# A change to a kernel

A Trainium2 kernel in raw Bass. Each change is traced through the code before it is run; then its result is given, and at the end why.

## The inputs

From the reference program:

~~~python
kernel_name = 'mk_adaln_ffn_d2_seqx_r2_a3fd0e'
~~~

The reference program's inputs, by name, type and shape:

~~~text
x: float32 [32, 128, 2048]
itok_B_3_7: int32 [32]
itok_B_0_7: int32 [32]
itok_B_2182_4065: int32 [32]
_lenS: int32 [32]
L0_cond_A: float32 [8, 2048, 16]
L0_cond_B: float32 [8, 16, 2048]
L0_ffn_up: float32 [16, 128, 512]
L0_ffn_down: float32 [16, 512, 128]
L0_ffn_perm: int32 [2048]
L1_cond_W_sess: float32 [8, 128, 256]
L1_cond_b_sess: float32 [8, 256]
L1_cond_W2: float32 [256, 128]
L1_cond_b2: float32 [128]
L1_ffn_qweight: int32 [2048, 1536]
L1_ffn_weight_scale: float32 [2048, 1]
L1_ffn_weight_zero_point: float32 [2048, 1]
L1_ffn_bias: float32 [2048]
~~~

## The kernel

This version passes the check below. Parts that the changes do not touch are left out, as marked.

~~~python
from contextlib import ExitStack
import numpy as np
import concourse.bass as bass
from concourse import mybir
F32 = mybir.dt.float32
F32R = mybir.dt.float32r
BF16 = mybir.dt.bfloat16
F16 = mybir.dt.float16
I32 = mybir.dt.int32
ALU = mybir.AluOpType
ACT = mybir.ActivationFunctionType
P = 128
B, C, D = 32, 128, 2048
NA, R = 8, 16
H, M = 16, 512
NS, HID = 8, 256
NK = D // P
GB = 4
GT = GB * C
NG = B // GB
HQ = 4
NQ = H // HQ
MT = M // P
KG = 7 * R
NIT = NQ * NG
STEPS = NIT * HQ
UNROLL = 8
LAST = STEPS // UNROLL
AHEAD = 2
KC = NK // HQ
CREDIT = 1
def earlier(i, k, lag):
    i2, k2 = i + (k - lag) // UNROLL, (k - lag) % UNROLL
    if isinstance(i, int) and not 0 <= i2 < LAST:
        return None
    return i2, k2
def step_loop(engine, body, tail):
    for k in range(UNROLL):
        body(0, k, k // HQ + AHEAD)
    with engine.Fori(1, (NG - AHEAD) // 2) as i:
        for k in range(UNROLL):
            body(i, k, 2 * i + (k // HQ + AHEAD))
    with engine.Fori((NG - AHEAD) // 2, LAST) as i:
        for k in range(UNROLL):
            body(i, k, None)
    for k in range(tail):
        body(LAST, k, None)
def wait(engine, sem, count):
    if not (isinstance(count, int) and count <= 0):
        engine.wait_ge(sem, count)
def build(nc, xT, adown, bdown, up, down, w_sess, b_sess, w2, b2, qw, dense, perm, perm_row,
          adapter, session, chan_len, time_len, ident, expand, rows, out):
    with ExitStack() as top:
        def sem(name):
            return top.enter_context(nc.semaphore(name))
        def sb(ctx, name, shape, dt):
            return ctx.enter_context(nc.sbuf_tensor(name, shape, dt))
        g_dram = nc.dram_tensor("g_parts", [H, 3, R, NA, M], BF16).ap()
        bx_dram = nc.dram_tensor("bx_parts", [NG, P, GT], BF16).ap()
        ws_dram = nc.dram_tensor("ws_parts", [NS * C + 1, 2 * HID], F32).ap()
        y_dram = nc.dram_tensor("y_rows", [NIT, P, HQ, GT], F32).ap()
        x1_dram = nc.dram_tensor("x1_rows", [NG * D, GT], F32).ap()
        ident_sb = sb(top, "ident_sb", [P, P], F32)
        rows_sb = sb(top, "rows_sb", [P, 2], F32)
        perm_sb = sb(top, "perm_sb", [P, NK], I32)
        shift = sb(top, "shift", [P, NK], I32)
        ysum = sb(top, "ysum", [P, STEPS], F32)
        dense_sb = sb(top, "dense_sb", [P, 3, NK], F32)
# ... lines 69 to 76 left out
        b2_sb = sb(st01, "b2_sb", [P, 1], F32)
        w2h = sb(st01, "w2h", [P, 2, P], F32R)
        w2l = sb(st01, "w2l", [P, 2, P], F32R)
        dwt = sb(st01, "dwt", [P, HQ, 2, MT, P], F32R)
        gw = sb(st01, "gw", [P, HQ, NA, M], BF16)
        bxw = sb(st01, "bxw", [P, 2, GT], BF16)
        xt = sb(st01, "xt", [P, 2, HQ, GT], F32)
        psum = top.enter_context(nc.psum_tensor("psum", [P, 8, 512], F32))
        s_small = sem("small_loaded")
        s_tab = sem("tables_ready")
        s_up = sem("up_loaded")
        s_bld = sem("b_loaded")
        s_apg = sem("a_rows_loaded")
        s_acol = sem("a_tiles_picked")
        s_xc = [sem(f"x_chunk_loaded{c}") for c in range(2)]
        s_xcu = sem("x_chunk_used")
        s_draw = sem("down_loaded")
        s_dpart = sem("down_part_made")
        s_gmm = sem("g_product")
        s_ghi = sem("g_high")
        s_gsp = sem("g_split")
        s_gst = sem("g_stored")
        s_bxa = sem("bx_chunk_added")
        s_bxe = sem("bx_copied")
        s_sel = sem("select_ready")
        s_bxs = sem("bx_selected")
        s_bsp = sem("bx_split")
        s_bst = sem("bx_stored")
        s_bst1 = sem("later_bx_stored")
        s_wsp = sem("w_split")
        s_wst = sem("w_stored")
        s_dhi = sem("down_high")
        s_dv = sem("vector_step")
        s_bmid = sem("bx_middle")
        s_tot = sem("y_totals")
        s_ph1 = sem("stage0_done")
        st0 = ExitStack()
        up_sb = sb(st0, "up_sb", [P, 2, M], F32)
        arow = sb(st0, "arow", [P, NK, P], F32)
        acol = sb(st0, "acol", [P, 2, P], F32)
        zrow = sb(st0, "zrow", [1, 2 * HID], F32)
        gpart = sb(st0, "gpart", [P, 3, 2, M], BF16)
        grest = sb(st0, "grest", [P, 2, M], F32)
        cmask = sb(st0, "cmask", [P, B], F32)
        w_row = sb(st0, "w_row", [P, 2, B], F32)
        wraw = sb(st0, "wraw", [P, NS, HID], F32)
        wsp = sb(st0, "wsp", [P, NS, 2, HID], F32R)
        draw0 = sb(st0, "draw0", [P, HQ, MT * P], F32)
        w2raw = sb(st0, "w2raw", [P, 2, P], F32)
        ad_i = sb(st0, "ad_i", [P, B], I32)
        se_i = sb(st0, "se_i", [P, B], I32)
        cl_i = sb(st0, "cl_i", [P, B], I32)
        tl_i = sb(st0, "tl_i", [P, B], I32)
        pr_i = sb(st0, "pr_i", [P, D], I32)
        bs_sb = sb(st0, "bs_sb", [P, 2, NS], F32)
# ... lines 132 to 154 left out
        expand_sb = sb(stb, "expand_sb", [P, P], F32)
# ... lines 156 to 162 left out
        U = [psum[:, 0:2, :], psum[:, 2:4, :]]
        DN, TX, YP, TY = (psum[:, b, :] for b in range(4, 8))
# ... lines 165 to 167 left out
        s_dld = sem("down_parts_ready")
# ... lines 169 to 174 left out
        s_gl = sem("gelu_done")
        s_gs = sem("gelu_split")
# ... lines 177 to 218 left out
        s_acc = sem("dense_product")
        s_t = sem("zero_point_applied")
        s_du = sem("scale_applied")
        s_o = sem("out_ready")
        s_os = [sem(f"out_stored{n}") for n in range(8)]
        block = top.enter_context(nc.Block())
        SMALL = 16 * 14
        def wait_y_used(eng, g, half, k):
            hh = 2 * g + half
            if k >= 4:
                wait(eng, s_yu, hh * (NK - 1) + k - 3)
            elif not (isinstance(hh, int) and hh == 0):
                if k < 3:
                    eng.wait_ge(s_yu, (hh - 1) * (NK - 1) + k + NK - 3)
                else:
                    eng.wait_ge(s_acc, hh * 8)
        def enter_stage1(eng):
            eng.wait_ge(s_ph1, 4)
        @block.sync
        def _(sp):
            for dst, src in ((perm_sb, perm), (ad_i, adapter), (se_i, session), (cl_i, chan_len),
                             (tl_i, time_len), (rows_sb, rows), (ident_sb, ident),
                             (expand_sb, expand), (pr_i, perm_row), (b2_sb, b2)):
                sp.dma_start(dst[:], src[:]).then_inc(s_small, 16)
            sp.dma_start(bs_sb[:].rearrange("p a b -> p (a b)"), b_sess[:]).then_inc(s_small, 16)
            sp.dma_start(dense_sb[:].rearrange("p a b -> p (a b)"), dense[:]).then_inc(s_small, 16)
            sp.dma_start(w2raw[:].rearrange("p a b -> p (a b)"), w2[:]).then_inc(s_small, 16)
            sp.dma_start(wraw[:], w_sess[:].rearrange("(s c) h -> c s h", c=C)).then_inc(s_small, 16)
            sp.dma_start(bcol[:], bdown.rearrange("(k p) r -> p k r", p=P)).then_inc(s_bld, 16)
            def load_chunk(g, c):
                for h in range(2):
                    row = g * D + (c * KC + h * (KC // 2)) * P
                    row = row if isinstance(row, int) else sp.snap(row)
                    wait(sp, s_xcu, 2 * (HQ * g + c) + h - 1)
                    sp.dma_start(xch[:, h, :, :],
                                 xT[bass.ds(row, KC // 2 * P), :].rearrange("(k p) t -> p k t", p=P)).then_inc(s_xc[h], 16)
            def load_up(g):
                g = g if isinstance(g, int) else sp.snap(g)
                wait(sp, s_gmm, g)
                sp.dma_start(up_sb[:].rearrange("p h m -> p (h m)"),
                             up[:, bass.ds(g * 2 * M, 2 * M)]).then_inc(s_up, 16)
            def load_down(q, dst):
                sp.dma_start(dst[:].rearrange("p a m -> p (a m)"),
                             down[:, q * HQ * MT * P:(q + 1) * HQ * MT * P]).then_inc(s_draw, 16)
            load_up(0)
            load_chunk(0, 0)
            load_down(0, draw0)
            for c in range(1, HQ):
                load_chunk(0, c)
            load_up(1)
            for c in range(HQ):
                load_chunk(1, c)
            with sp.Fori(2, H // 2) as g:
                load_up(g)
            def load_bx(g, par, free, stored):
                g = g if isinstance(g, int) else sp.snap(g)
                if not (isinstance(stored, int) and stored == 0):
                    wait(sp, s_bst1, stored)
                    sp.sem_inc(s_sp_seen, 1)
                wait(sp, s_u, free)
                sp.dma_start(bxw[:, par, :],
                             bx_dram[bass.ds(g, 1), :, :].rearrange("o p m -> (o p) m")).then_inc(s_bld1[par], 16)
            for q in range(NQ):
                for hq in range(HQ):
                    h = q * HQ + hq
                    wait(sp, s_u, 2 * (STEPS // NQ * q - HQ + 1 + hq) if q else 0)
                    if h % 2 == 0:
                        sp.wait_ge(s_gst, 48 * (h // 2 + 1))
                    for rep in range(4):
                        parts, lo, n = ((0, 2), 2 * R * rep, 2 * R) if rep < 3 else ((2, 3), 6 * R, R)
                        sp.dma_start(gw[lo:lo + n, hq, :, :].rearrange("p a m -> p (a m)"),
                                     g_dram[h, parts[0]:parts[1], :, :, :].rearrange("x r a m -> (x r) (a m)")).then_inc(s_gld[hq], 16)
                def iteration(j, par):
                    it = NG * q + 2 * j + par
                    ahead = q == 0 and not (isinstance(j, int) and j == NG // 2 - 1)
                    if ahead:
                        for c in range(2):
                            load_chunk(it + AHEAD, c)
                    if not (isinstance(j, int) and it == NIT - 1):
                        last = isinstance(j, int) and j == NG // 2 - 1 and par == 1
                        load_bx((2 * j + par + 1) % NG, 1 - par, 2 * HQ * it, 0 if q or last else 64 * it)
                    if ahead:
                        for c in range(2, HQ):
                            load_chunk(it + AHEAD, c)
                if q == 0:
                    sp.wait_ge(s_bst, 64 * AHEAD)
                    load_bx(0, 0, 0, 0)
                iteration(0, 0)
                iteration(0, 1)
                with sp.Fori(1, NG // 2 - 1) as j:
                    iteration(j, 0)
                    iteration(j, 1)
                if q + 1 < NQ:
                    if q == 0:
                        sp.wait_ge(s_bst1, 64 * (NG - AHEAD))
                    else:
                        sp.wait_ge(s_dld, HQ * (q + 1))
                    load_down(q + 1, draw)
                iteration(NG // 2 - 1, 0)
                iteration(NG // 2 - 1, 1)
            sp.wait_ge(s_ph2, 4)
            def load_half(g, half):
                for k in range(NK):
                    n = k % 4
                    it = g + NG * (k // HQ)
                    it = it if isinstance(it, int) else sp.snap(it)
                    wait(sp, s_ysp, (2 * g + half) * NK + k - 3)
                    sp.dma_start(yr[:, n, :],
                                 y_dram[bass.ds(it, 1), :, k % HQ, :].rearrange("o p t -> (o p) t")).then_inc(s_yld[n], 16)
                    if 6 <= k < 14 and not (isinstance(g, int) and g == 0 and half == 0):
                        load_x1(g, half, k - 6)
            def load_x1(g, half, n):
                row = g * D + (half - 1) * 8 * P + n * P
                row = row if isinstance(row, int) else sp.snap(row)
                if n == 0 and isinstance(g, int):
                    sp.wait_ge(s_qf, NK)
                wait(sp, s_o, (2 * g + half - 1) * 8 + n - 3)
                sp.dma_start(x1r[:, n % 4, :], x1_dram[bass.ds(row, P), :]).then_inc(s_x1l[n % 4], 16)
            load_half(0, 0)
            load_half(0, 1)
# ... lines 339 to 341 left out
            for n in range(8):
                load_x1(NG, 0, n)
            for n in range(8):
                sp.wait_ge(s_os[n], 16 * NG * 2)
        @block.gpsimd
        def _(pool):
            pool.wait_ge(s_small, SMALL)
            for k in range(NK):
                nc.gpsimd.indirect_dma_start(
                    arow[:, k, :], None, adown[:],
                    bass.IndirectOffsetOnAxis(ap=perm_sb[:, k:k + 1], axis=0)).then_inc(s_apg, 16)
            pool.wait_ge(s_apg, 16 * NK)
            pool.wait_ge(s_tab, 1)
            def gather_x(it, par, n):
                nc.gpsimd.tensor_copy(sx_idx[:, par, :], x_idx[:, bass.ds(it, 1), :].rearrange("p o h -> p (o h)")).then_inc(s_idx, 1)
                pool.wait_ge(s_idx, n)
                pool.sem_inc(s_seen, 1)
                for hq in range(HQ):
                    nc.gpsimd.indirect_dma_start(
                        xt[:, par, hq, :], None, xT[:],
                        bass.IndirectOffsetOnAxis(ap=sx_idx[:, par, hq:hq + 1], axis=0)).then_inc(s_xld[par], 16)
            def gather_w(it, par, n):
                nc.gpsimd.tensor_copy(sw_idx[:, par, :], w_idx[:, bass.ds(it, 1), :].rearrange("p o h -> p (o h)")).then_inc(s_idx, 1)
                pool.wait_ge(s_idx, n)
                pool.sem_inc(s_seen, 1)
                for b in range(GB):
                    nc.gpsimd.indirect_dma_start(
                        ws[:, par, b, :, :].rearrange("p x h -> p (x h)").bitcast(F32), None, ws_dram[:],
                        bass.IndirectOffsetOnAxis(ap=sw_idx[:, par, b:b + 1], axis=0)).then_inc(s_wld[par], 16)
            def scatter_x1(it, par, hq):
                pool.wait_ge(s_x1, HQ * it + hq + 1)
                pool.sem_inc(s_seen, 1)
                nc.gpsimd.indirect_dma_start(
                    x1_dram[:], bass.IndirectOffsetOnAxis(ap=sx_idx[:, par, hq:hq + 1], axis=0),
                    xt[:, par, hq, :], None).then_inc(s_x1st[par], 16)
# ... lines 377 to 382 left out
            def down_parts(q, hq):
                pool.wait_ge(s_draw, 16 * (q + 1))
                nc.gpsimd.tensor_copy(dwt[:, hq, 0, :, :].rearrange("p m d -> p (m d)"), draw[:, hq, :]).then_inc(s_dpart, 1)
                pool.wait_ge(s_dpart, (q - 1) * HQ + hq + 1)
                nc.gpsimd.tensor_tensor(dwt[:, hq, 1, :, :].rearrange("p m d -> p (m d)"), draw[:, hq, :],
                                        dwt[:, hq, 0, :, :].rearrange("p m d -> p (m d)").bitcast(F32),
                                        ALU.subtract).then_inc(s_dld, 1)
# ... lines 390 to 403 left out
            def store_bx(g):
                pool.wait_ge(s_bsp, g + 1)
                pool.sem_inc(s_seen, 1)
                for lo, part in ((0, 0), (32, 1), (64, 2), (96, 0)):
                    pool.dma_start(bx_dram[bass.ds(g, 1), lo:lo + 32, :].rearrange("o p t -> (o p) t"),
                                   bxp[lo:lo + 32, part, :]).then_inc(s_bst1, 16)
            for q in range(NQ):
                def pair(j):
                    for par in range(2):
                        it = NG * q + 2 * j + par
                        iteration(it, par, q if isinstance(j, int) and j == NG // 2 - 1 and par == 1 else None)
                        if q == 0 and not (isinstance(j, int) and j == NG // 2 - 1):
                            store_bx(it + AHEAD)
# ... lines 417 to 424 left out
            for k in range(NK):
                wait(pool, s_qf, k - 1)
                nc.gpsimd.indirect_dma_start(
                    qraw[:, k % 2, :], None, qw[:],
                    bass.IndirectOffsetOnAxis(ap=perm_sb[:, k:k + 1], axis=0)).then_inc(s_q[k % 2], 16)
            with pool.Fori(0, 2 * NG) as hh:
                for n in range(8):
                    row = pool.snap(hh * 8 * P + n * P)
                    pool.wait_ge(s_o, hh * 8 + n + 1)
                    pool.sem_inc(s_seen, 1)
                    pool.dma_start(out[bass.ds(row, P), :], dt_[:, n, :]).then_inc(s_os[n], 16)
        @block.tensor
        def _(pe):
            pe.wait_ge(s_bld, 16)
            def weights(g):
                pe.wait_ge(s_up, 16 * g + 16)
                pe.wait_ge(s_acol, g + 1)
                wait(pe, s_gsp, g)
                for n in range(2):
                    mm = nc.tensor.matmul(psum[:, n, :], acol[:, n, :], up_sb[:, n, :], start=True, stop=True)
                mm.then_inc(s_gmm, 1)
            def bx_chunk(g, c):
                n = HQ * g + c
                wait(pe, s_bxa, n)
                for k in range(KC):
                    h = k // (KC // 2)
                    if k % (KC // 2) == 0:
                        pe.wait_ge(s_xc[h], 16 * (n + 1))
                    mm = nc.tensor.matmul(TY, bcol[:, c * KC + k, :], xch[:, h, k % (KC // 2), :],
                                          start=(k == 0), stop=(k == KC - 1))
                    if k % (KC // 2) == KC // 2 - 1:
                        mm.then_inc(s_xcu, 1)
            def bx_select(g):
                pe.wait_ge(s_bxa, HQ * (g + 1))
                pe.wait_ge(s_sel, g + 1)
                for b in range(GB):
                    mm = nc.tensor.matmul(YP[:, b * C:(b + 1) * C], sel[:, b, :],
                                          bx_sb[:, b * C:(b + 1) * C], start=True, stop=True)
                mm.then_inc(s_bxs, 1)
            for g in range(AHEAD):
                weights(g)
                for c in range(HQ):
                    bx_chunk(g, c)
                bx_select(g)
                pe.wait_ge(s_bxe, g + 1)
            with pe.Fori(AHEAD, H // 2) as g:
                weights(g)
            pe.wait_ge(s_gsp, H // 2)
            pe.sem_inc(s_ph1, 1)
            enter_stage1(pe)
            adapters = ad_v[0:1, :, :].rearrange("p i b -> p (i b)")
            chosen = [None] * GB
            def hidden(i, k, part):
                u = U[(k + part) % 2]
                for m in range(2):
                    for b in range(GB):
                        col = (2 * part + m) * P
                        g_tile = gw[0:KG, k % HQ, bass.ds(chosen[b], 1), col:col + P].rearrange("p o m -> p (o m)")
                        mm = nc.tensor.matmul(u[:, m, b * C:(b + 1) * C], g_tile,
                                              bxw[0:KG, k // HQ, b * C:(b + 1) * C], start=True, stop=True)
                mm.then_inc(s_u, 1)
            def step(i, k, group):
                s = UNROLL * i + k
                now, dn, tx = earlier(i, k, 0), earlier(i, k, 1), earlier(i, k, 2)
                m1, m2, ty = earlier(i, k, 6), earlier(i, k, 7), earlier(i, k, 8)
                if now:
# ... lines 491 to 495 left out
                    if k < HQ:
                        pe.wait_ge(s_gld[k], 64 * (i // (NG // 2) + 1))
                    wait(pe, s_gl, 2 * s)
                    hidden(i, k, 0)
                if tx:
# ... lines 501 to 578 left out
            for b in range(B):
                pe.wait_ge(s_sd, b + 2)
                bank = b // GB
                mm = nc.tensor.matmul(psum[:, bank, b % GB * C:(b % GB + 1) * C], ones[:], sdiag[:, b % 2, :],
                                      start=True, stop=True)
                mm.then_inc(s_sm, 1)
            def dense_group(g):
                for half in range(2):
                    for k in range(NK):
                        pe.wait_ge(s_qf, k + 1)
                        pe.wait_ge(s_ysp, g * 2 * NK + half * NK + k + 1)
                        for n in range(8):
                            if k == 0:
                                if half == 0 and isinstance(g, int):
                                    pe.wait_ge(s_se, n + 1)
                                else:
                                    pe.wait_ge(s_t, g * NK + half * 8 + n - 7)
                            col = (half * 8 + n) * P
                            nc.tensor.matmul(psum[:, n, :], q_sb[:, k, col:col + P], yh[:, k % 4, :],
                                             start=(k == 0), stop=False)
                            mm = nc.tensor.matmul(psum[:, n, :], q_sb[:, k, col:col + P], yl[:, k % 4, :],
                                                  start=False, stop=(k == NK - 1))
                            if k == NK - 1:
                                mm.then_inc(s_acc, 1)
                            elif n == 7:
                                mm.then_inc(s_yu, 1)
            dense_group(0)
            with pe.Fori(1, NG) as g:
                dense_group(g)
        @block.scalar
        def _(act):
            act.wait_ge(s_wsp, 1)
            act.dma_start(ws_dram[0:NS * C, :].rearrange("(s c) h -> c s h", c=C),
                          wsp[:].rearrange("p s x h -> p s (x h)").bitcast(F32)).then_inc(s_wst, 16)
            act.dma_start(ws_dram[NS * C:NS * C + 1, :], zrow[:]).then_inc(s_wst, 16)
            def prepare(g):
                act.wait_ge(s_gmm, g + 1)
                wait(act, s_gst, 48 * g)
                nc.scalar.activation(gpart[:, 0, :, :], psum[:, 0:2, :], ACT.Copy).then_inc(s_ghi, 1)
                act.wait_ge(s_gsp, g + 1)
                for part in range(3):
                    act.dma_start(g_dram[bass.ds(2 * g, 2), part, :, :, :].rearrange("h r a m -> (r a) h m"),
                                  gpart[:, part, :, :]).then_inc(s_gst, 16)
            def bx_copy(g):
                act.wait_ge(s_bxs, g + 1)
                nc.scalar.activation(bx_sb[:], YP, ACT.Copy).then_inc(s_bxe, 1)
            for g in range(AHEAD):
                prepare(g)
                if g == 0:
                    act.wait_ge(s_draw, 16)
                    nc.scalar.activation(dwt[:, :, 0, :, :].rearrange("p h m d -> p h (m d)"), draw0[:],
                                         ACT.Copy).then_inc(s_dhi, 1)
                bx_copy(g)
                act.wait_ge(s_bsp, g + 1)
                for lo, part in ((0, 0), (32, 1), (64, 2), (96, 0)):
                    act.dma_start(bx_dram[g, lo:lo + 32, :], bxp[lo:lo + 32, part, :]).then_inc(s_bst, 16)
            with act.Fori(AHEAD, H // 2) as g:
                prepare(g)
            act.wait_ge(s_wst, 32)
            act.wait_ge(s_gst, 48 * (H // 2))
            act.sem_inc(s_ph1, 1)
            enter_stage1(act)
            def gelu(i, k, part):
                s = UNROLL * i + k
                wait(act, s_dn, s - 1)
                nc.scalar.activation(ah[:, k % 2, part, :, :], U[(k + part) % 2], ACT.Gelu)
                wait(act, s_gs, 2 * s - 1 + part)
                nc.scalar.activation(raw[:, part, :, :], U[(k + part) % 2], ACT.Gelu).then_inc(s_gl, 1)
            def step(i, k, group):
                s = UNROLL * i + k
# ... lines 649 to 653 left out
                if tx:
# ... lines 655 to 658 left out
                    dst = xch_[:, tx[1] // HQ, :, tx[1] % HQ * P:(tx[1] % HQ + 1) * P]
                    nc.scalar.activation(dst, TX.rearrange("p (b t) -> p b t", b=GB), ACT.Copy).then_inc(s_xh, 1)
                if now:
                    act.wait_ge(s_u, 2 * s + 2)
                    gelu(i, k, 1)
                if ty:
                    v = UNROLL * ty[0] + ty[1]
                    act.wait_ge(s_ty, v + 1)
                    wait(act, s_yst, 16 * v + CREDIT)
                    nc.scalar.activation(yt[:].rearrange("p a b -> p (a b)"), TY, ACT.Copy).then_inc(s_ye, 1)
                if group is not None and k % HQ == HQ - 1:
                    bx_copy(group)
# ... lines 671 to 697 left out
            def unpack(k):
                act.wait_ge(s_qb, k + 1)
                nc.scalar.activation(q_sb[:, k, :], qraw[:, k % 2, :], ACT.Copy).then_inc(s_qf, 1)
            def y_high(g, half, k):
                act.wait_ge(s_yld[k % 4], 16 * (8 * g + 4 * half + k // 4 + 1))
                wait_y_used(act, g, half, k)
                nc.scalar.activation(yh[:, k % 4, :], yr[:, k % 4, :], ACT.Copy).then_inc(s_yh, 1)
            def scale(g, half):
                for n in range(8):
                    nn = 8 * (1 - half) + n
                    act.wait_ge(s_t, (2 * g + half - 1) * 8 + n + 1)
                    nc.scalar.activation(dt_[:, n, :], dt_[:, n, :], ACT.Identity, bias=dense_sb[:, 2, nn:nn + 1],
                                         scale=dense_sb[:, 0, nn:nn + 1]).then_inc(s_du, 1)
            def half_group(g, half):
                for k in range(3):
                    y_high(g, half, k)
                scale(g, half)
                for k in range(3, NK):
                    y_high(g, half, k)
# ... lines 717 to 727 left out
        def _(dve):
            done = 0
            def own(instruction):
                nonlocal done
                done += 1
                instruction.then_inc(s_dv, 1)
            def after_own():
                dve.wait_ge(s_dv, done)
            dve.wait_ge(s_small, SMALL)
            v = nc.vector
            for g in range(NG):
                own(v.tensor_scalar(x_idx[:, :, :].rearrange("p (q g) h -> p q g h", g=NG)[:, :, g, :],
                                    perm_sb[:].rearrange("p (q h) -> p q h", h=HQ), g * D, None, ALU.add))
            for q in range(NQ):
                own(v.tensor_copy(ad_v[:, q * NG:(q + 1) * NG, :].rearrange("p g b -> p (g b)"), ad_i[:]))
            own(v.tensor_scalar(w_row[:, 0, :], se_i[:], C, rows_sb[:, 0:1], ALU.mult, ALU.add))
# ... lines 744 to 757 left out
            own(v.tensor_tensor(w2l[:], w2raw[:], w2h[:].bitcast(F32), ALU.subtract))
            v.tensor_tensor(wsp[:, :, 1, :], wraw[:], wsp[:, :, 0, :].bitcast(F32), ALU.subtract).then_inc(s_wsp, 1)
            own(v.scalar_tensor_tensor(w_row[:, 1, :], w_row[:, 0, :], float(-NS * C), cmask[:], ALU.add, ALU.mult))
            after_own()
# ... lines 762 to 765 left out
                for x in range(2):
                    own(v.scalar_tensor_tensor(bias_v[:, x, :], seq[:, n, :], bs_sb[:, x, n:n + 1],
                                               bias_v[:, x, :], ALU.mult, ALU.add))
                after_own()
            v.tensor_copy(seq[:, 0, :], seq[:, 1, :]).then_inc(s_tab, 1)
            dve.wait_ge(s_tab, 1)
            dve.wait_ge(s_apg, 16 * NK)
            base = done
            def prepare(g):
                wait(dve, s_gmm, g)
                v.tensor_copy(acol[:], arow[:, bass.ds(2 * g, 2), :]).then_inc(s_acol, 1)
                dve.wait_ge(s_ghi, g + 1)
                v.tensor_tensor(grest[:], psum[:, 0:2, :], gpart[:, 0, :, :], ALU.subtract).then_inc(s_dv, 1)
                dve.wait_ge(s_dv, 2 * g + (base + 1))
                v.tensor_copy(gpart[:, 1, :, :], grest[:]).then_inc(s_dv, 1)
                dve.wait_ge(s_dv, 2 * g + (base + 2))
                v.tensor_tensor(gpart[:, 2, :, :], grest[:], gpart[:, 1, :, :], ALU.subtract).then_inc(s_gsp, 1)
                dve.wait_ge(s_gsp, g + 1)
            def bx_add(g, c):
                n = HQ * g + c
                if c == 0:
                    wait(dve, s_bxs, g)
                    for b in range(GB):
                        a = v.tensor_scalar(sel[:, b, :], expand_sb[:], amask[:, bass.ds(g * GB + b, 1)], None, ALU.mult)
                    a.then_inc(s_sel, 1)
                    wait(dve, s_bsp, g)
                    dve.wait_ge(s_xcu, 2 * n + 2)
                    v.tensor_copy(bx_sb[:], TY).then_inc(s_bxa, 1)
                else:
                    dve.wait_ge(s_bxa, n)
                    dve.wait_ge(s_xcu, 2 * n + 2)
                    v.tensor_tensor(bx_sb[:], bx_sb[:], TY, ALU.add).then_inc(s_bxa, 1)
            def bx_parts(g):
                dve.wait_ge(s_bxe, g + 1)
                if isinstance(g, int) and g <= AHEAD:
                    wait(dve, s_bst, 64 * g)
                else:
                    dve.wait_ge(s_bst1, 64 * (g - AHEAD))
                v.tensor_copy(bxp[:, 0, :], bx_sb[:]).then_inc(s_bmid, 1)
                dve.wait_ge(s_bmid, 3 * g + 1)
                v.tensor_tensor(bx_sb[:], bx_sb[:], bxp[:, 0, :], ALU.subtract).then_inc(s_bmid, 1)
                dve.wait_ge(s_bmid, 3 * g + 2)
                v.tensor_copy(bxp[:, 1, :], bx_sb[:]).then_inc(s_bmid, 1)
                dve.wait_ge(s_bmid, 3 * g + 3)
                v.tensor_tensor(bxp[:, 2, :], bx_sb[:], bxp[:, 1, :], ALU.subtract).then_inc(s_bsp, 1)
            for g in range(AHEAD):
                prepare(g)
                for c in range(HQ):
                    bx_add(g, c)
                    if g == 0 and c == 0:
                        dve.wait_ge(s_dhi, 1)
                        v.tensor_tensor(dwt[:, :, 1, :, :].rearrange("p h m d -> p h (m d)"), draw0[:],
                                        dwt[:, :, 0, :, :].rearrange("p h m d -> p h (m d)").bitcast(F32),
                                        ALU.subtract).then_inc(s_dld, 1)
                        dve.sem_inc(s_dld, HQ - 1)
                bx_parts(g)
            with dve.Fori(AHEAD, H // 2) as g:
                prepare(g)
            dve.wait_ge(s_wsp, 1)
            dve.wait_ge(s_dld, HQ)
            dve.sem_inc(s_ph1, 1)
            enter_stage1(dve)
            def low(par, slot, done_sem):
                v.tensor_tensor(al[:, par, slot, :, :], raw[:, slot, :, :],
                                ah[:, par, slot, :, :].bitcast(F32), ALU.subtract).then_inc(done_sem, 1)
            def step(i, k, group):
                s = UNROLL * i + k
                now, dn, tx = earlier(i, k, 0), earlier(i, k, 1), earlier(i, k, 2)
                m2, ym_item = earlier(i, k, 7), earlier(i, k, 8)
                if ym_item:
# ... lines 836 to 839 left out
                    v.scalar_tensor_tensor(ym[:], permrow_f[:, bass.ds(ym_item[0] // (NG // 2) * HQ * P, HQ * P)],
                                           time_f[:, bass.ds(b, 1)], yb[:], ALU.is_lt, ALU.mult,
                                           accum_out=ysum[:, bass.ds(v3, 1)]).then_inc(s_ym, 1)
                if m2:
                    v2 = UNROLL * m2[0] + m2[1]
# ... lines 845 to 847 left out
                    dve.wait_ge(s_gh1, v2 + 1)
                    v.tensor_tensor(ml[:], raw[:, 2, :, :], mh[:].bitcast(F32), ALU.subtract).then_inc(s_gs1, 1)
                if now:
                    dve.wait_ge(s_gl, 2 * s + 1)
                    wait(dve, s_dn, s - 1)
                    low(k % 2, 0, s_gs)
                if tx:
                    j = UNROLL * tx[0] + tx[1]
                    dve.wait_ge(s_xh, j + 1)
                    cols = slice(tx[1] % HQ * P, (tx[1] % HQ + 1) * P)
                    par = tx[1] // HQ
                    v.tensor_tensor(xcl_[:, par, :, cols], TX.rearrange("p (b t) -> p b t", b=GB),
                                    xch_[:, par, :, cols].bitcast(F32), ALU.subtract).then_inc(s_xl, 1)
                if now:
                    dve.wait_ge(s_gl, 2 * s + 2)
                    low(k % 2, 1, s_gs)
                if group is not None:
                    bx_add(group, k % HQ)
                if dn:
                    j = UNROLL * dn[0] + dn[1]
                    par, hq = dn[1] // HQ, dn[1] % HQ
                    dve.wait_ge(s_dn, j + 1)
                    dve.wait_ge(s_xld[par], 16 * HQ * (dn[0] + 1))
                    v.tensor_tensor(xt[:, par, hq, :], xt[:, par, hq, :], DN, ALU.add).then_inc(s_x1, 1)
                if group is not None and k % HQ == HQ - 1:
                    bx_parts(group)
            step_loop(dve, step, 8)
            for watched, count in ((s_x1, STEPS), (s_ym, STEPS), (s_xl, STEPS), (s_gs1, STEPS)):
                dve.wait_ge(watched, count)
            dve.sem_inc(s_ph2, 1)
            dve.wait_ge(s_ph2, 4)
# ... lines 879 to 885 left out
            for b in range(B):
                wait(dve, s_sm, b - 1)
                v.tensor_scalar(sdiag[:, b % 2, :], ident_sb[:], ytot[:, b:b + 1], None, ALU.mult).then_inc(s_sd, 1)
            def bits(k):
                dve.wait_ge(s_q[k % 2], 16 * (k // 2 + 1))
                v.tensor_scalar(qraw[:, k % 2, :], qraw[:, k % 2, :], shift[:, k:k + 1], 63,
                                ALU.logical_shift_right, ALU.bitwise_and).then_inc(s_qb, 1)
            def y_low(g, half, k):
                dve.wait_ge(s_yh, (2 * g + half) * NK + k + 1)
                v.tensor_tensor(yl[:, k % 4, :], yr[:, k % 4, :], yh[:, k % 4, :].bitcast(F32),
                                ALU.subtract).then_inc(s_ysp, 1)
            def zero_point(g, half):
                last_g = g - 1 if half == 0 else g
                for n in range(8):
                    nn = 8 * (1 - half) + n
                    dve.wait_ge(s_acc, (2 * g + half - 1) * 8 + n + 1)
                    wait(dve, s_os[n], 16 * (2 * g + half - 1))
                    v.scalar_tensor_tensor(dt_[:, n, :], sum_sb[:, bass.ds(last_g, 1), :].rearrange("p o t -> p (o t)"),
                                           nzero[:, nn:nn + 1], psum[:, n, :], ALU.mult, ALU.add).then_inc(s_t, 1)
            def add_x1(g, half, n):
                e = (2 * g + half - 1) * 8 + n
                dve.wait_ge(s_du, e + 1)
                dve.wait_ge(s_x1l[n % 4], 16 * (2 * (2 * g + half - 1) + n // 4 + 1))
                v.tensor_tensor(dt_[:, n, :], dt_[:, n, :], x1r[:, n % 4, :], ALU.add).then_inc(s_o, 1)
            def half_group(g, half):
                for k in range(3):
                    y_low(g, half, k)
                zero_point(g, half)
                for k in range(3, NK):
                    y_low(g, half, k)
                    if 5 <= k < 13:
                        add_x1(g, half, k - 5)
# ... lines 918 to 929 left out
def kernel(x, itok_B_3_7, itok_B_0_7, itok_B_2182_4065, _lenS, L0_cond_A, L0_cond_B, L0_ffn_up, L0_ffn_down,
# ... lines 931 to 934 left out
    def spread(a):
        a = np.asarray(a)
        return np.ascontiguousarray(np.broadcast_to(a[None, :], (P, a.shape[0])))
    def columns(a):
        return np.asarray(a).reshape(NK, P).T
# ... lines 940 to 967 left out
    args = {name: nc.dram_tensor(name, a.shape, mybir.dt.from_np(a.dtype), kind="ExternalInput").ap()
            for name, a in arrays.items()}
    out = nc.dram_tensor("out", [NG * D, GT], F32, kind="ExternalOutput").ap()
# ... lines 971 to 974 left out
~~~

## The check

Each version is built for the chip and then run in the instruction-level simulator with its race detector on. The run must end, and the outputs must be finite and agree with the reference within bounds. A version can fail by a data race, a semaphore race, a deadlock, NaN or inf, wrong values, a read of memory that it has not written, or a refusal by the build. The simulator fills memory that was never written with NaN and refuses most reads of bytes that still belong to an earlier tile. The race detector takes semaphore waits and drains, with what follows from them, as order. Queue order serves between TensorE's matmuls and transposes, except in the row-tile case below; on another engine it does not order a compute instruction's write after an earlier compute instruction's read, whatever the distance. It also counts as data races, when nothing orders them, two engines on one PSUM bank and 32-partition quadrant, reads included; two matmuls from different row tiles of one tiling mode into one bank and quadrant; and two Pool instructions in which different Q7 cores both read or both write the same 16 partitions, the cores being counted from each operand's start partition. A wait on an engine's compute instruction covers its earlier compute instructions. Most reads of SBUF or PSUM bytes last written under another tensor's name are refused, padding included.

## Change 1, to the kernel above

~~~diff
--- before.py
+++ after.py
@@ -45,6 +45,14 @@
             body(i, k, None)
     for k in range(tail):
         body(LAST, k, None)
+def stage0_order(chunk, select, weights):
+    pairs = {2: (0, 1), 3: (2,), 4: (3, 4), 5: (5, 6), 6: (7,)}
+    for n in range(AHEAD * HQ):
+        chunk(n // HQ, n % HQ)
+        for pair in pairs.get(n, ()):
+            weights(pair)
+        if n % HQ == HQ - 1:
+            select(n // HQ)
 def wait(engine, sem, count):
     if not (isinstance(count, int) and count <= 0):
         engine.wait_ge(sem, count)
@@ -84,7 +92,8 @@
         psum = top.enter_context(nc.psum_tensor("psum", [P, 8, 512], F32))
         s_small = sem("small_loaded")
         s_tab = sem("tables_ready")
-        s_up = sem("up_loaded")
+        s_perm = sem("perm_loaded")
+        s_up = [sem(f"up_loaded{n}") for n in range(2)]
         s_bld = sem("b_loaded")
         s_apg = sem("a_rows_loaded")
         s_acol = sem("a_tiles_picked")
@@ -95,7 +104,7 @@
         s_gmm = sem("g_product")
         s_ghi = sem("g_high")
         s_gsp = sem("g_split")
-        s_gst = sem("g_stored")
+        s_gst = [sem(f"g_stored{n}") for n in range(2)]
         s_bxa = sem("bx_chunk_added")
         s_bxe = sem("bx_copied")
         s_sel = sem("select_ready")
@@ -111,11 +120,11 @@
         s_tot = sem("y_totals")
         s_ph1 = sem("stage0_done")
         st0 = ExitStack()
-        up_sb = sb(st0, "up_sb", [P, 2, M], F32)
+        up_sb = sb(st0, "up_sb", [P, 2, 2, M], F32)
         arow = sb(st0, "arow", [P, NK, P], F32)
-        acol = sb(st0, "acol", [P, 2, P], F32)
+        acol = sb(st0, "acol", [P, 2, 2, P], F32)
         zrow = sb(st0, "zrow", [1, 2 * HID], F32)
-        gpart = sb(st0, "gpart", [P, 3, 2, M], BF16)
+        gpart = sb(st0, "gpart", [P, 2, 3, 2, M], BF16)
         grest = sb(st0, "grest", [P, 2, M], F32)
         cmask = sb(st0, "cmask", [P, B], F32)
         w_row = sb(st0, "w_row", [P, 2, B], F32)
@@ -222,7 +231,7 @@
         s_o = sem("out_ready")
         s_os = [sem(f"out_stored{n}") for n in range(8)]
         block = top.enter_context(nc.Block())
-        SMALL = 16 * 14
+        SMALL = 16 * 13
         def wait_y_used(eng, g, half, k):
             hh = 2 * g + half
             if k >= 4:
@@ -236,14 +245,7 @@
             eng.wait_ge(s_ph1, 4)
         @block.sync
         def _(sp):
-            for dst, src in ((perm_sb, perm), (ad_i, adapter), (se_i, session), (cl_i, chan_len),
-                             (tl_i, time_len), (rows_sb, rows), (ident_sb, ident),
-                             (expand_sb, expand), (pr_i, perm_row), (b2_sb, b2)):
-                sp.dma_start(dst[:], src[:]).then_inc(s_small, 16)
-            sp.dma_start(bs_sb[:].rearrange("p a b -> p (a b)"), b_sess[:]).then_inc(s_small, 16)
-            sp.dma_start(dense_sb[:].rearrange("p a b -> p (a b)"), dense[:]).then_inc(s_small, 16)
-            sp.dma_start(w2raw[:].rearrange("p a b -> p (a b)"), w2[:]).then_inc(s_small, 16)
-            sp.dma_start(wraw[:], w_sess[:].rearrange("(s c) h -> c s h", c=C)).then_inc(s_small, 16)
+            sp.dma_start(perm_sb[:], perm[:]).then_inc(s_perm, 16)
             sp.dma_start(bcol[:], bdown.rearrange("(k p) r -> p k r", p=P)).then_inc(s_bld, 16)
             def load_chunk(g, c):
                 for h in range(2):
@@ -252,24 +254,21 @@
                     wait(sp, s_xcu, 2 * (HQ * g + c) + h - 1)
                     sp.dma_start(xch[:, h, :, :],
                                  xT[bass.ds(row, KC // 2 * P), :].rearrange("(k p) t -> p k t", p=P)).then_inc(s_xc[h], 16)
-            def load_up(g):
-                g = g if isinstance(g, int) else sp.snap(g)
-                wait(sp, s_gmm, g)
-                sp.dma_start(up_sb[:].rearrange("p h m -> p (h m)"),
-                             up[:, bass.ds(g * 2 * M, 2 * M)]).then_inc(s_up, 16)
+            def load_up(n):
+                wait(sp, s_gmm, n - 1)
+                sp.dma_start(up_sb[:, n % 2, :, :].rearrange("p h m -> p (h m)"),
+                             up[:, n * 2 * M:(n + 1) * 2 * M]).then_inc(s_up[n % 2], 16)
             def load_down(q, dst):
                 sp.dma_start(dst[:].rearrange("p a m -> p (a m)"),
                              down[:, q * HQ * MT * P:(q + 1) * HQ * MT * P]).then_inc(s_draw, 16)
-            load_up(0)
-            load_chunk(0, 0)
-            load_down(0, draw0)
-            for c in range(1, HQ):
-                load_chunk(0, c)
-            load_up(1)
-            for c in range(HQ):
-                load_chunk(1, c)
-            with sp.Fori(2, H // 2) as g:
-                load_up(g)
+            for n in range(AHEAD * HQ):
+                load_chunk(n // HQ, n % HQ)
+                if n == 1:
+                    load_down(0, draw0)
+                    load_up(0)
+                    load_up(1)
+                elif 2 <= n:
+                    load_up(n)
             def load_bx(g, par, free, stored):
                 g = g if isinstance(g, int) else sp.snap(g)
                 if not (isinstance(stored, int) and stored == 0):
@@ -283,7 +282,7 @@
                     h = q * HQ + hq
                     wait(sp, s_u, 2 * (STEPS // NQ * q - HQ + 1 + hq) if q else 0)
                     if h % 2 == 0:
-                        sp.wait_ge(s_gst, 48 * (h // 2 + 1))
+                        sp.wait_ge(s_gst[h // 2 % 2], 48 * (h // 4 + 1))
                     for rep in range(4):
                         parts, lo, n = ((0, 2), 2 * R * rep, 2 * R) if rep < 3 else ((2, 3), 6 * R, R)
                         sp.dma_start(gw[lo:lo + n, hq, :, :].rearrange("p a m -> p (a m)"),
@@ -292,14 +291,11 @@
                     it = NG * q + 2 * j + par
                     ahead = q == 0 and not (isinstance(j, int) and j == NG // 2 - 1)
                     if ahead:
-                        for c in range(2):
+                        for c in range(HQ):
                             load_chunk(it + AHEAD, c)
                     if not (isinstance(j, int) and it == NIT - 1):
                         last = isinstance(j, int) and j == NG // 2 - 1 and par == 1
                         load_bx((2 * j + par + 1) % NG, 1 - par, 2 * HQ * it, 0 if q or last else 64 * it)
-                    if ahead:
-                        for c in range(2, HQ):
-                            load_chunk(it + AHEAD, c)
                 if q == 0:
                     sp.wait_ge(s_bst, 64 * AHEAD)
                     load_bx(0, 0, 0, 0)
@@ -345,7 +341,7 @@
                 sp.wait_ge(s_os[n], 16 * NG * 2)
         @block.gpsimd
         def _(pool):
-            pool.wait_ge(s_small, SMALL)
+            pool.wait_ge(s_perm, 16)
             for k in range(NK):
                 nc.gpsimd.indirect_dma_start(
                     arow[:, k, :], None, adown[:],
@@ -437,11 +433,13 @@
         def _(pe):
             pe.wait_ge(s_bld, 16)
             def weights(g):
-                pe.wait_ge(s_up, 16 * g + 16)
+                par = g % 2
+                pe.wait_ge(s_up[par], 16 * (g // 2 + 1))
                 pe.wait_ge(s_acol, g + 1)
-                wait(pe, s_gsp, g)
+                wait(pe, s_gsp, g - 1)
                 for n in range(2):
-                    mm = nc.tensor.matmul(psum[:, n, :], acol[:, n, :], up_sb[:, n, :], start=True, stop=True)
+                    mm = nc.tensor.matmul(psum[:, 2 * par + n, :], acol[:, par, n, :], up_sb[:, par, n, :],
+                                          start=True, stop=True)
                 mm.then_inc(s_gmm, 1)
             def bx_chunk(g, c):
                 n = HQ * g + c
@@ -457,18 +455,14 @@
             def bx_select(g):
                 pe.wait_ge(s_bxa, HQ * (g + 1))
                 pe.wait_ge(s_sel, g + 1)
+                if isinstance(g, int) and g < AHEAD:
+                    wait(pe, s_bxe, g)
                 for b in range(GB):
                     mm = nc.tensor.matmul(YP[:, b * C:(b + 1) * C], sel[:, b, :],
                                           bx_sb[:, b * C:(b + 1) * C], start=True, stop=True)
                 mm.then_inc(s_bxs, 1)
-            for g in range(AHEAD):
-                weights(g)
-                for c in range(HQ):
-                    bx_chunk(g, c)
-                bx_select(g)
-                pe.wait_ge(s_bxe, g + 1)
-            with pe.Fori(AHEAD, H // 2) as g:
-                weights(g)
+            stage0_order(bx_chunk, bx_select, weights)
+            pe.wait_ge(s_bxe, AHEAD)
             pe.wait_ge(s_gsp, H // 2)
             pe.sem_inc(s_ph1, 1)
             enter_stage1(pe)
@@ -607,35 +601,46 @@
                 dense_group(g)
         @block.scalar
         def _(act):
-            act.wait_ge(s_wsp, 1)
-            act.dma_start(ws_dram[0:NS * C, :].rearrange("(s c) h -> c s h", c=C),
-                          wsp[:].rearrange("p s x h -> p s (x h)").bitcast(F32)).then_inc(s_wst, 16)
-            act.dma_start(ws_dram[NS * C:NS * C + 1, :], zrow[:]).then_inc(s_wst, 16)
+            for dst, src in ((ad_i, adapter), (rows_sb, rows), (expand_sb, expand), (se_i, session),
+                             (cl_i, chan_len), (tl_i, time_len), (ident_sb, ident), (b2_sb, b2)):
+                act.dma_start(dst[:], src[:]).then_inc(s_small, 16)
+            act.dma_start(pr_i[:], perm_row[:]).then_inc(s_small, 16)
+            act.dma_start(bs_sb[:].rearrange("p a b -> p (a b)"), b_sess[:]).then_inc(s_small, 16)
+            act.dma_start(dense_sb[:].rearrange("p a b -> p (a b)"), dense[:]).then_inc(s_small, 16)
+            act.dma_start(w2raw[:].rearrange("p a b -> p (a b)"), w2[:]).then_inc(s_small, 16)
+            act.dma_start(wraw[:], w_sess[:].rearrange("(s c) h -> c s h", c=C)).then_inc(s_small, 16)
             def prepare(g):
+                par = g % 2
                 act.wait_ge(s_gmm, g + 1)
-                wait(act, s_gst, 48 * g)
-                nc.scalar.activation(gpart[:, 0, :, :], psum[:, 0:2, :], ACT.Copy).then_inc(s_ghi, 1)
+                wait(act, s_gst[par], 48 * (g // 2))
+                nc.scalar.activation(gpart[:, par, 0, :, :], psum[:, 2 * par:2 * par + 2, :], ACT.Copy).then_inc(s_ghi, 1)
                 act.wait_ge(s_gsp, g + 1)
                 for part in range(3):
-                    act.dma_start(g_dram[bass.ds(2 * g, 2), part, :, :, :].rearrange("h r a m -> (r a) h m"),
-                                  gpart[:, part, :, :]).then_inc(s_gst, 16)
+                    act.dma_start(g_dram[2 * g:2 * g + 2, part, :, :, :].rearrange("h r a m -> (r a) h m"),
+                                  gpart[:, par, part, :, :]).then_inc(s_gst[par], 16)
             def bx_copy(g):
                 act.wait_ge(s_bxs, g + 1)
                 nc.scalar.activation(bx_sb[:], YP, ACT.Copy).then_inc(s_bxe, 1)
-            for g in range(AHEAD):
-                prepare(g)
-                if g == 0:
+            def chunk(g, c):
+                if (g, c) == (0, 1):
                     act.wait_ge(s_draw, 16)
                     nc.scalar.activation(dwt[:, :, 0, :, :].rearrange("p h m d -> p h (m d)"), draw0[:],
                                          ACT.Copy).then_inc(s_dhi, 1)
+                if (g, c) == (1, 1):
+                    act.wait_ge(s_wsp, 1)
+                    act.dma_start(ws_dram[0:NS * C, :].rearrange("(s c) h -> c s h", c=C),
+                                  wsp[:].rearrange("p s x h -> p s (x h)").bitcast(F32)).then_inc(s_wst, 16)
+                    act.dma_start(ws_dram[NS * C:NS * C + 1, :], zrow[:]).then_inc(s_wst, 16)
+            def select(g):
                 bx_copy(g)
                 act.wait_ge(s_bsp, g + 1)
                 for lo, part in ((0, 0), (32, 1), (64, 2), (96, 0)):
                     act.dma_start(bx_dram[g, lo:lo + 32, :], bxp[lo:lo + 32, part, :]).then_inc(s_bst, 16)
-            with act.Fori(AHEAD, H // 2) as g:
-                prepare(g)
+            stage0_order(chunk, select, prepare)
+            act.wait_ge(s_bst, 64 * AHEAD)
             act.wait_ge(s_wst, 32)
-            act.wait_ge(s_gst, 48 * (H // 2))
+            for n in range(2):
+                act.wait_ge(s_gst[n], 48 * (H // 4))
             act.sem_inc(s_ph1, 1)
             enter_stage1(act)
             def gelu(i, k, part):
@@ -734,6 +739,7 @@
             def after_own():
                 dve.wait_ge(s_dv, done)
             dve.wait_ge(s_small, SMALL)
+            dve.wait_ge(s_perm, 16)
             v = nc.vector
             for g in range(NG):
                 own(v.tensor_scalar(x_idx[:, :, :].rearrange("p (q g) h -> p q g h", g=NG)[:, :, g, :],
@@ -769,17 +775,20 @@
                 after_own()
             v.tensor_copy(seq[:, 0, :], seq[:, 1, :]).then_inc(s_tab, 1)
             dve.wait_ge(s_tab, 1)
-            dve.wait_ge(s_apg, 16 * NK)
             base = done
             def prepare(g):
-                wait(dve, s_gmm, g)
-                v.tensor_copy(acol[:], arow[:, bass.ds(2 * g, 2), :]).then_inc(s_acol, 1)
+                par = g % 2
+                part = gpart[:, par, :, :, :]
+                if g == 0:
+                    dve.wait_ge(s_apg, 16 * NK)
+                wait(dve, s_gmm, g - 1)
+                v.tensor_copy(acol[:, par, :, :], arow[:, 2 * g:2 * g + 2, :]).then_inc(s_acol, 1)
                 dve.wait_ge(s_ghi, g + 1)
-                v.tensor_tensor(grest[:], psum[:, 0:2, :], gpart[:, 0, :, :], ALU.subtract).then_inc(s_dv, 1)
+                v.tensor_tensor(grest[:], psum[:, 2 * par:2 * par + 2, :], part[:, 0, :, :], ALU.subtract).then_inc(s_dv, 1)
                 dve.wait_ge(s_dv, 2 * g + (base + 1))
-                v.tensor_copy(gpart[:, 1, :, :], grest[:]).then_inc(s_dv, 1)
+                v.tensor_copy(part[:, 1, :, :], grest[:]).then_inc(s_dv, 1)
                 dve.wait_ge(s_dv, 2 * g + (base + 2))
-                v.tensor_tensor(gpart[:, 2, :, :], grest[:], gpart[:, 1, :, :], ALU.subtract).then_inc(s_gsp, 1)
+                v.tensor_tensor(part[:, 2, :, :], grest[:], part[:, 1, :, :], ALU.subtract).then_inc(s_gsp, 1)
                 dve.wait_ge(s_gsp, g + 1)
             def bx_add(g, c):
                 n = HQ * g + c
@@ -808,19 +817,15 @@
                 v.tensor_copy(bxp[:, 1, :], bx_sb[:]).then_inc(s_bmid, 1)
                 dve.wait_ge(s_bmid, 3 * g + 3)
                 v.tensor_tensor(bxp[:, 2, :], bx_sb[:], bxp[:, 1, :], ALU.subtract).then_inc(s_bsp, 1)
-            for g in range(AHEAD):
-                prepare(g)
-                for c in range(HQ):
-                    bx_add(g, c)
-                    if g == 0 and c == 0:
-                        dve.wait_ge(s_dhi, 1)
-                        v.tensor_tensor(dwt[:, :, 1, :, :].rearrange("p h m d -> p h (m d)"), draw0[:],
-                                        dwt[:, :, 0, :, :].rearrange("p h m d -> p h (m d)").bitcast(F32),
-                                        ALU.subtract).then_inc(s_dld, 1)
-                        dve.sem_inc(s_dld, HQ - 1)
-                bx_parts(g)
-            with dve.Fori(AHEAD, H // 2) as g:
-                prepare(g)
+            def chunk(g, c):
+                bx_add(g, c)
+                if (g, c) == (0, 1):
+                    dve.wait_ge(s_dhi, 1)
+                    v.tensor_tensor(dwt[:, :, 1, :, :].rearrange("p h m d -> p h (m d)"), draw0[:],
+                                    dwt[:, :, 0, :, :].rearrange("p h m d -> p h (m d)").bitcast(F32),
+                                    ALU.subtract).then_inc(s_dld, 1)
+                    dve.sem_inc(s_dld, HQ - 1)
+            stage0_order(chunk, bx_parts, prepare)
             dve.wait_ge(s_wsp, 1)
             dve.wait_ge(s_dld, HQ)
             dve.sem_inc(s_ph1, 1)
@@ -858,9 +863,6 @@
                     par = tx[1] // HQ
                     v.tensor_tensor(xcl_[:, par, :, cols], TX.rearrange("p (b t) -> p b t", b=GB),
                                     xch_[:, par, :, cols].bitcast(F32), ALU.subtract).then_inc(s_xl, 1)
-                if now:
-                    dve.wait_ge(s_gl, 2 * s + 2)
-                    low(k % 2, 1, s_gs)
                 if group is not None:
                     bx_add(group, k % HQ)
                 if dn:
@@ -869,6 +871,9 @@
                     dve.wait_ge(s_dn, j + 1)
                     dve.wait_ge(s_xld[par], 16 * HQ * (dn[0] + 1))
                     v.tensor_tensor(xt[:, par, hq, :], xt[:, par, hq, :], DN, ALU.add).then_inc(s_x1, 1)
+                if now:
+                    dve.wait_ge(s_gl, 2 * s + 2)
+                    low(k % 2, 1, s_gs)
                 if group is not None and k % HQ == HQ - 1:
                     bx_parts(group)
             step_loop(dve, step, 8)
~~~

### Trace

**Step 1. Hunks in order.**
- `stage0_order` is new: it runs chunk, weights pairs and select in a fixed interleave.
- `s_perm` is added; `s_up` and `s_gst` become lists of two.
- `up_sb`, `acol` and `gpart` gain a parity dimension.
- `SMALL` becomes 16*13; thirteen small loads move from SP to ACT.
- `load_up` and the SP stage-0 order are rewritten. The `gw` loads wait on `s_gst[h // 2 % 2]`.
- SP `iteration` loads all four chunks before `load_bx`.
- Pool waits on `s_perm` only.
- PE `weights` uses banks 0-1 or 2-3; `bx_select` gains a `s_bxe` wait.
- ACT and DVE `prepare` use parity; the dwt split moves to (0,1), the ws stores to (1,1).
- DVE stage 1: `low(k % 2, 1, s_gs)` moves after `bx_add` and the `dn` add.

**Step 2. Small loads.** ACT issues eight in its loop, then pr_i, bs_sb, dense_sb, w2raw and wraw: 13, so `16 * 13` is exact. DVE reads perm_sb for x_idx after `dve.wait_ge(s_perm, 16)`. Pool gathers arow after the same semaphore, and waits `s_tab` before anything built from the other tables; DVE raises `s_tab` after `s_small`. PE and ACT reach their printed uses of those tables through `s_ph1`. Nothing is read before it is loaded.

**Step 3. Stage-0 order by hand.** chunk(0,0); (0,1); (0,2), w0, w1; (0,3), w2, select 0; (1,0), w3, w4; (1,1), w5, w6; (1,2), w7; (1,3), select 1. All eight weights pairs appear once, and PE, ACT and DVE share the order.

**Step 4. Does SP deadlock against PE?**
- SP issues chunk (0,0), (0,1), down, up0, up1, then (0,2), up2, (0,3), up3, (1,0), up4, (1,1), up5, (1,2), up6, (1,3), up7.
- up2 waits `s_gmm` 1; PE does w0 after (0,2), already loaded. Chunk (0,3) then follows.
- At n=4 PE needs up4, which waits gmm 3, given by w2.
- PE needs up6 inside n=5: SP first issues chunk (1,2), whose waits are xcu 11 and 12; PE's chunk (1,1) gave those. up6 then waits gmm 5, given by w4.
- w7 needs up7, behind chunk (1,3): xcu 13 and 14, given by PE's chunk (1,2); gmm 6 comes from w5.

No cycle on this side.

**Step 5. Do PE, ACT and DVE wait in a ring?** w0 needs acol 1: DVE reaches prepare(0) after bx_add(0,2) and the dwt split. The split waits `s_dhi`; ACT waits `s_draw`, issued by SP after chunk (0,1), whose waits are xcu 1 and 2. w1 needs acol 2, which follows DVE finishing prepare(0); that needs ghi 1 from ACT, which needs only gmm 1. Select 0: PE raises `s_bxs`, ACT copies, DVE's bx_parts waits bxe 1, ACT waits bsp 1 and stores. Then bx_add(1,0) waits bxs 1 and bsp 1, both met. bx_parts(1) waits bst 64, from ACT's first stores. Select 1 waits bxe 1. The (1,1) wait on `s_wsp` depends only on DVE's table work. This closes.

**Step 6. Double-buffer races.**
- Banks: w2 overwrites banks 0-1 after `wait(pe, s_gsp, g - 1)`, gsp 1. DVE's grest read precedes that, and DVE waited ghi 1, so ACT's read is covered. w1 writes banks 2-3 while ACT reads 0-1: different banks. The last w7 waits gsp 6, which is prepare(5), the earlier user of banks 2-3.
- acol: prepare(2) waits gmm 1, so w0 has read slot 0.
- up_sb: up2 waits gmm 1 likewise.
- gpart: prepare(2) on ACT waits `s_gst[0]` 48, the three stores of group 0; DVE's later parts follow through ghi.
- grest is single, but prepare ends with `dve.wait_ge(s_gsp, g + 1)`, so its last read is complete.
- The dv counts are base+1 to base+16; nothing in bx_add touches `s_dv`.

**Step 7. Split-semaphore counts.** `s_up[par]` waits 16*(g//2+1); the later load on a slot cannot issue until PE consumed the former, so one DMA is in flight per semaphore. `s_gst[n]` ends at 4 groups × 48 = 192 = `48 * (H // 4)`. SP at h=0 waits gst[0] 48, h=2 gst[1] 48, h=4 gst[0] 96, h=14 gst[1] 192: group h//2 each time. The Trainium skill's DMA page warns that intermediate counts prove nothing and that two DMAs in flight sharing a semaphore can mislead; here the next group's three stores are issued only after the full former count, so each threshold is a full one.

**Step 8. YP and bx_sb.** The PE wait on bxe moved from after select to before the next. Select 1 overwrites YP after bxe 1, so ACT's read is done. bx_sb is rewritten by bx_add(1,0) after bsp 1, behind bxe 1, behind bxs 1. `pe.wait_ge(s_bxe, AHEAD)` still precedes stage 1.

**Step 9. SP iteration reorder: can load_bx come too late?** At it=0 chunk (2,3) half 1 waits xcu 2*11 = 22, the finish of chunk (2,2). DVE's `bx_add(group, k % HQ)` pairs that with step 2. bxw[1] is first read by hidden at step 4 (`k // HQ`). In the middle, it=3 needs chunk (5,2), step 14, before hidden at step 16. So load_bx waits on work of the current iteration, which does not read the next slot. Its `64 * it` store count was reachable before and is now only asked later. PE's bx_chunk place in step and Pool's iteration are partly left out, including any reader of `s_sp_seen`.

**Step 10. DVE low moved.** Could bx_add or dn wait on something needing low(1) of step s? bx_add needs xcu of this step's chunk. dn needs `s_dn` for s-1, whose inputs come from low of step s-1. ACT gelu(s,1) waits gs 2s, also from step s-1. The increment order low 0, low 1 stays. `raw[:,1]` is rewritten at s+1 only after gs 2s+2. al's slot is freed by the low(0) wait `s_dn` s-1, still earlier. TY and DN reads rest on their own waits, `s_xcu` and `s_dn`, not on the `s_gl` wait now placed later. Printed lines show no cycle and no race.

**Step 11. Operands and space.** `part` is an AP sliced again, as `U[...]` is; gpart stays bf16 and its shapes match. Growth is 4096 + 1024 + 6144 = 11264 bytes in stage 0; the total cannot be formed.

**Step 12. Weighing.** No fault was found. The riskiest new access is w2 writing banks 0-1 again, closed by `wait(pe, s_gsp, g - 1)`. The residual doubt is the later load_bx against left-out Pool and PE lines, and SBUF space. The forecast is a pass.

Verdict before the run: it passes the check (chance of passing: 83 in 100).

### Result

The version passed the check.

## Why change 1 passed

A near version failed with a semaphore race:

~~~text
SemaphoreRace: Activation (I-8988) waits for semaphore $116 g_stored >= 48, which can be met by Activation (I-8977) (incremented it to 16), Activation (I-8978) (incremented it to 32), Activation (I-8979) (incremented it to 48) and also by Activation (I-8983) (incremented it to 64), Activation (I-8984) (incremented it to 80), Activation (I-8985) (incremented it to 96): on hardware the wait may pass after either.
~~~

From that version to this one:

~~~diff
--- before.py
+++ after.py
@@ -105,5 +105,5 @@
         s_ghi = sem("g_high")
         s_gsp = sem("g_split")
-        s_gst = sem("g_stored")
+        s_gst = [sem(f"g_stored{n}") for n in range(2)]
         s_bxa = sem("bx_chunk_added")
         s_bxe = sem("bx_copied")
@@ -283,5 +283,5 @@
                     wait(sp, s_u, 2 * (STEPS // NQ * q - HQ + 1 + hq) if q else 0)
                     if h % 2 == 0:
-                        sp.wait_ge(s_gst, 48 * (h // 2 + 1))
+                        sp.wait_ge(s_gst[h // 2 % 2], 48 * (h // 4 + 1))
                     for rep in range(4):
                         parts, lo, n = ((0, 2), 2 * R * rep, 2 * R) if rep < 3 else ((2, 3), 6 * R, R)
@@ -613,10 +613,10 @@
                 par = g % 2
                 act.wait_ge(s_gmm, g + 1)
-                wait(act, s_gst, 48 * (g - 1))
+                wait(act, s_gst[par], 48 * (g // 2))
                 nc.scalar.activation(gpart[:, par, 0, :, :], psum[:, 2 * par:2 * par + 2, :], ACT.Copy).then_inc(s_ghi, 1)
                 act.wait_ge(s_gsp, g + 1)
                 for part in range(3):
                     act.dma_start(g_dram[2 * g:2 * g + 2, part, :, :, :].rearrange("h r a m -> (r a) h m"),
-                                  gpart[:, par, part, :, :]).then_inc(s_gst, 16)
+                                  gpart[:, par, part, :, :]).then_inc(s_gst[par], 16)
             def bx_copy(g):
                 act.wait_ge(s_bxs, g + 1)
@@ -640,5 +640,6 @@
             act.wait_ge(s_bst, 64 * AHEAD)
             act.wait_ge(s_wst, 32)
-            act.wait_ge(s_gst, 48 * (H // 2))
+            for n in range(2):
+                act.wait_ge(s_gst[n], 48 * (H // 4))
             act.sem_inc(s_ph1, 1)
             enter_stage1(act)
~~~

The weak place is the pipelining of the g stores. With `gpart` doubled, ACT's `prepare(g)` issues group g's three stores while group g-1's may still be in flight, because it waits only for the group that last used the same slot.

In the near version all groups raise one `s_gst`, and the wait is `wait(act, s_gst, 48 * (g - 1))`. At g=2 that is 48, meant for group 0's three stores. Group 1's three had already been issued on the same semaphore with no wait for group 0's between, so their increments can make up the 48 too. The message says so: the wait for 48 can be met by I-8977 to I-8979 or by I-8983 to I-8985; at 48 a group, their counts make them groups 0 and 1.

The deciding rule comes from the message, and the Trainium skill's DMA page agrees: two DMAs in flight that share a semaphore can fill each other's count, so one semaphore per in-flight slot.

Here the stores raise `s_gst[par]` and the wait is `wait(act, s_gst[par], 48 * (g // 2))`. Group g's stores follow the full count of group g-2 on their semaphore, so only one group per semaphore is in flight. SP's `s_gst[h // 2 % 2]` with `48 * (h // 4 + 1)` and ACT's two final waits for `48 * (H // 4)` = 192 follow the split.

On a chip. No chip run of this version is shown, and a pass in the simulator leaves that open.

The trace in hindsight. The forecast was right. Step 7 decided it: it counted the split semaphores and cited the warning about DMAs sharing one; step 6 gave the slot reuse, `s_gst[0]` at 48 for group 2.

Step 9's figure for it=3, chunk (5,2) at step 14, holds: group 5's chunks 0 to 3 go with steps 12 to 15, and SP waits there at most for xcu 2*(4*5+3)+1-1 = 46, met by chunk (5,2) at step 14. 

Steps 9 and 12 left open the later `load_bx` against left-out PE and Pool lines, and the stage-0 space; the pass settles both, the first for the simulator only.

To carry over. When a buffer read by DMA stores is doubled so that two groups of stores can be in flight, check that each slot has its own semaphore and that every waiter's count was recomputed for the split.
